# A change to a kernel

A Trainium2 kernel in raw Bass. Each change is traced through the code before it is run; then its result is given, and at the end why.

## The inputs

From the reference program:

~~~python
kernel_name = 'mk_decoder_preln_d1_seqx_r4_23ee3c'
~~~

The reference program's inputs, by name, type and shape:

~~~text
x: float32 [4, 512, 512]
ctx_512: float32 [4, 512, 128]
L0_attn_weight_qkv: float32 [3072, 512]
L0_attn_weight_proj: float32 [512, 2048]
L0_ffn_gate_w: float32 [8, 512]
L0_ffn_w1: float32 [8, 352, 512]
L0_ffn_w2: float32 [8, 352, 512]
L0_ffn_w3: float32 [8, 512, 352]
L0_ffn_sw1: float32 [704, 512]
L0_ffn_sw2: float32 [704, 512]
L0_ffn_sw3: float32 [512, 704]
~~~

## The kernel

This version passes the check below. Parts that the changes do not touch are left out, as marked.

~~~python
from collections import namedtuple
from contextlib import ExitStack
import concourse.bass as bass
from concourse import mybir
P = 128
ALU = mybir.AluOpType
ACT = mybir.ActivationFunctionType
AX_X = mybir.AxisListType.X
F32 = mybir.dt.float32
F32R = mybir.dt.float32r
BF16 = mybir.dt.bfloat16
BATCH, SEQ, HID = 4, 512, 512
TOK_TILES = SEQ // P
TILES = BATCH * TOK_TILES
KC = HID // P
GROUPS, QPG, D = 4, 4, 128
NPROJ = QPG + 2
EPS = 1e-5
MASKED = -3.0e38
ATT_SCALE = float(D) ** -0.5
PROJ_ORDER = [QPG, QPG + 1, 0, 1, 2, 3]
UNITS = QPG * TOK_TILES
class Count:
    def __init__(self, sem, start=0):
        self.sem, self.start, self.n = sem, start, 0
    def mark(self, ins):
        ins.then_inc(self.sem, 1)
        self.n += 1
        return self.start + self.n
# ... lines 30 to 45 stand in the diff
        plan = side_work(b, first, last)
        for s in range(UNITS + (3 if b == BATCH - 1 and last else 0)):
            start = [op for op, at in START_CROSS if at == (b, s)] if last else []
            ops += start[0:1]
# ... lines 50 to 68 stand in the diff
    return op[0] == "turn" or (op[0] == "chain" and op[1] == "vt")
FIRST, MIDDLE, LAST = (True, False), (False, False), (False, True)
STEPS = {place: attention_steps(*place) for place in (FIRST, MIDDLE, LAST)}
N_CHAIN = sum(map(is_chain, STEPS[MIDDLE]))
N_TURN = sum(map(is_turn, STEPS[MIDDLE]))
N_UNIT, N_HEAD, N_QKV, N_SPLIT = BATCH * UNITS, BATCH * QPG, BATCH * NPROJ, NPROJ + QPG
assert N_CHAIN % 2 == 0 and N_TURN % 2 == 0 and N_HEAD % 2 == 0
def walk(place):
    c, t, k = (TOK_TILES, 1, 0) if place == FIRST else (0, 0, 0)
    for op in STEPS[place]:
        yield op, c, t, k
        c += is_chain(op)
# ... lines 81 to 93 stand in the diff
    p = PROJ_ORDER[piece]
    return slice(p * P, (p + 1) * P)
def unit_of(u):
    return u // UNITS % BATCH, u // TOK_TILES % QPG, u % TOK_TILES
def products(pe, dst, pairs):
    for n, (lhs, rhs) in enumerate(pairs):
        last = pe.matmul(dst, lhs, rhs, start=(n == 0), stop=(n == len(pairs) - 1))
    return last
def turned(pe, dst, src, ident):
    return pe.matmul(dst, src, ident, start=True, stop=True, is_transpose=True)
def moments(eng, count, src, st, first, n, s_var):
    for t in range(n):
        tile_moments(eng, count, src, st, first, t)
    gather_moments(eng, count, st, first, n, s_var)
def tile_moments(eng, count, src, st, first, t):
    count.mark(eng.bn_stats(st["stats"][:, first + t, :], src[:, t, :]))
def gather_moments(eng, count, st, first, n, s_var):
    tiles = slice(first, first + n)
    eng.wait_ge(count.sem, count.start + count.n)
    count.mark(eng.memset(st["nt"][:, tiles], 0.0))
    for t in range(first, first + n):
        ready = count.mark(eng.bn_aggr(st["mv"][:, t, :], st["stats"][:, t, :]))
# ... lines 116 to 127 left out
KV, XG, XD = 8, 4, 16
# ... lines 129 to 134 left out
def cross_steps(kv, m_left):
    turns = {0: ("k", 0, 2), 1: ("q", 0, 2), 2: ("m", 1, 0), 4: ("o", 0, -2), 6: ("m", 0, 1), 7: ("q", 1, 2)}
    ops = []
    s_units = iter(range(XG * TOK_TILES))
    for k in range(8):
        units = [("s", next(s_units)) for _ in range(2)] if m_left >= 1 else []
        ops += units[0:1]
        if m_left >= 0:
            ops += [("st", 2 * k + 1), ("st", 2 * k)]
        ops += units[1:]
        if k in turns and (m_left >= turns[k][2] if turns[k][0] != "o" else kv >= 2):
            ops.append(("t",) + turns[k])
        if kv >= 1 and m_left >= -1 and k % 2:
            ops.append(("pv", k // 2))
        ops.append(("end", k))
    return ops
# ... lines 151 to 155 left out
SINCE = [next(d for d in range(1, 17) if BANKS[n - d] == BANKS[n]) for n in range(16)]
# ... lines 157 to 168 left out
TOP = 2
# ... lines 170 to 182 left out
RING = 3
# ... lines 184 to 186 left out
COLUMN = {s: n for n, s in enumerate(BIG_AT + SMALL_AT)}
Step = namedtuple("Step", "x load y opens closes")
def ffn_steps():
# ... lines 190 to 193 left out
    for s in range(N_SLOT):
        for _ in range(2 if COLUMN[s] < N_BIG else 1):
            steps.append(Step(x, 2 + s, x, True, True))
# ... lines 197 to 203 left out
LOAD_FIRST = [min(i for i, s in enumerate(FFN) if s.load == n) for n in range(N_LOAD)]
LOAD_LAST = [max(i for i, s in enumerate(FFN) if s.load == n) for n in range(N_LOAD)]
X_FIRST = [min(i for i, s in enumerate(FFN) if s.x == n) for n in range(N_Y)]
X_LAST = [max(i for i, s in enumerate(FFN) if s.x == n) for n in range(N_Y)]
# ... lines 208 to 222 left out
TURNS = [("g", 0), ("x", 0)] + [("g", t) for t in range(1, EARLY_LOGITS)]
# ... lines 224 to 230 left out
def mixed_before(i):
    plan = {4: 4, 5: 8, 6: 13, 7: 18, 8: 23, 9: 28}
    return plan.get(i - TAIL_AT, 0) if i < N_FFN else TOP * TILES
def over_items(item):
    def batch(b, before, left):
        for kv in range(KV):
            item(b, kv, cross_steps(before + kv, left - kv))
    def run(eng):
# ... lines 239 to 242 left out
        for kv in range(2):
            item(BATCH, kv, cross_steps(KV, -1 - kv))
    return run
def build(nc, x, ctx_in, w_qkv_t, w_proj_t, gate_t, w1_t, w2_t, w3_t, kinds, out):
# ... lines 247 to 254 left out
    with ExitStack() as whole:
# ... lines 256 to 259 left out
        ps = whole.enter_context(nc.psum_tensor("ps", [P, 8, 512], F32))
# ... lines 261 to 277 left out
        s_wp = [sem(f"s_wp{n}") for n in range(NPROJ)]
        s_wo = sem("s_wo")
        s_wh = sem("s_wh")
        s_wl = sem("s_wl")
# ... lines 282 to 286 left out
        s_te = sem("s_te")
# ... lines 288 to 290 left out
        s_g = sem("s_g")
        s_q = sem("s_q")
        s_ql = sem("s_ql")
        s_tl = sem("s_tl")
        s_res = sem("s_res")
        S_BANK, T_BANK, O_BANK, G_BANK = 0, 2, 4, 6
# ... lines 297 to 360 left out
        wh = sba("wh", [P, KC, NPROJ * P], F32R)
        woh = sba("woh", [P, QPG, HID], F32R)
        with ExitStack() as come:
            w_raw = come.enter_context(nc.sbuf_tensor("w_raw", [P, KC, NPROJ * P], F32))
            wo_raw = come.enter_context(nc.sbuf_tensor("wo_raw", [P, QPG, HID], F32))
        wl = sba("wl", [P, KC, NPROJ * P], F32R)
        wol = sba("wol", [P, QPG, HID], F32R)
        qh = sba("qh", [P, QPG, SEQ], F32R)
        ql = sba("ql", [P, QPG, SEQ], F32R)
# ... lines 370 to 374 left out
        pth = sba("pth", [P, 4 * TOK_TILES - 3, P], F32R)
        ptl = sba("ptl", [P, 4 * TOK_TILES - 3, P], F32R)
        probs_all = sba("probs", [P, TOK_TILES * (TOK_TILES + 1) // 2 * P])
        probs = [probs_all[:, i * (i + 1) // 2 * P:(i + 1) * (i + 2) // 2 * P] for i in range(TOK_TILES)]
        ah = sba("ah", [P, QPG, SEQ], F32R)
        with ExitStack() as come:
            staged = come.enter_context(nc.sbuf_tensor("staged", [P, QPG, SEQ], F32))
        al = sba("al", [P, QPG, SEQ], F32R)
# ... lines 383 to 397 left out
        q3 = sbb("q3", [P, 2, 2, SEQ], F32R)
# ... lines 399 to 438 left out
        place = sbc("place", [P, TOP, TILES], mybir.dt.int32)
# ... lines 440 to 458 left out
        before_t = sbc("before_t", [P, P], BF16)
        ones_b = sbc("ones_b", [P, P], BF16)
        gate_s = sbc("gate_s", [P, KC, EXPERTS])
        weights_1 = block_of_weights(1)
        weights = [block_of_weights(0), weights_1, weights_2]
        w12_raw, w3_raw, w12h, w12l, w3h, w3l = ([w[k] for w in weights] for k in range(6))
        pc.close()
        gate_ps = ps[:, LOGIT, 0:EXPERTS * TILES].rearrange("p (t e) -> p t e", t=TILES)
        rank_ps = ps[:, RANK, 0:EXPERTS * (TILES + 1)]
        rows_x = nc.dram_tensor("rows_x", (SORTED, HID), F32).ap()
        rows_y = nc.dram_tensor("rows_y", (SORTED, HID), F32).ap()
        block = whole.enter_context(nc.Block())
        @block.sync
        def _(sp):
            for b in range(BATCH):
                sp.dma_start(res[:, b * TOK_TILES:(b + 1) * TOK_TILES, :], x_v[b]).then_inc(s_x[b], 16)
                if b == 0:
                    for n in range(NPROJ):
                        sp.dma_start(w_raw[:, :, columns(n)], w_v[0][:, :, columns(n)]).then_inc(s_wp[n], 16)
            sp.dma_start(wo_raw[:, :, :], wo_v[0]).then_inc(s_wo, 16)
            for g in range(GROUPS - 1):
# ... lines 480 to 486 stand in the diff
            with sp.Fori(0, BATCH - 1) as b:
                sp.wait_ge(s_kc, 2 * TOK_TILES * b + 2 * TOK_TILES)
                sp.dma_start(ctx_s[:, :, :], ctx_v[b + 1]).then_inc(s_ctx, 16)
            def load_piece(which, load):
                buf = load % RING
                if 2 <= load < 2 + N_SLOT:
                    col = COLUMN[load - 2]
                    block = sp.value_load(slot_i[0:1, col:col + 1], min_val=0, max_val=EXPERTS - 1)
                else:
                    block = EXPERTS + (load if load < 2 else load - 2 - N_SLOT)
                if load >= RING:
                    last = LOAD_LAST[load - RING]
                    if which < 2:
                        sp.wait_ge((s_h1, s_h2)[which], last + 1)
                    else:
                        sp.wait_ge(s_y, last + 1)
                if which < 2:
                    sp.dma_start(w12_raw[buf][:, :, which, :], (w1_v, w2_v)[which][:, :, bass.ds(block * WIDE, WIDE)])\
                        .then_inc(s_wd[which][buf], 16)
                else:
                    sp.dma_start(w3_raw[buf][:, :, :], w3_t[bass.ds(block * WIDE, WC * P), :]
                                 .rearrange("(i p) n -> p i n", p=P)).then_inc(s_wd[which][buf], 16)
# ... lines 509 to 512 left out
            def take_rows(q):
                if q >= 4:
                    sp.wait_ge(s_ft, HEAD_TILES + q - 4 + 1)
                sp.dma_start(mixed[:, q % 4, :], rows_x[row_of(q):row_of(q) + P, :]).then_inc(s_xr[q % 4], 16)
            def keep_rows(q):
                sp.wait_ge(s_ya, q + 1)
                sp.dma_start(rows_y[row_of(q):row_of(q) + P, :], y_s[:, q % Y_RING, :]).then_inc(s_ys[q % Y_RING], 16)
            sp.wait_ge(s_zero, 1)
            sp.dma_start(rows_x.rearrange("(n p) c -> p n c", p=P),
                         w3_raw[0][:, 0:1, :].to_broadcast([P, SORTED // P, HID])).then_inc(s_blank, 16)
            for which in range(2):
                load_piece(which, 0)
            sp.wait_ge(s_blank, 16)
            load_piece(2, 0)
            sp.wait_ge(s_to, ITEMS)
            sp.dma_start(gate_s[:, :, :], gate_v).then_inc(s_gw, 16)
            for which in range(3):
                load_piece(which, 1)
            sp.wait_ge(s_tab, 1)
            sp.wait_ge(s_sort, 16 * TOP * TILES)
            for q in range(2):
                take_rows(q)
            sp.wait_ge(s_ft, HEAD_TILES)
            for which in range(3):
                load_piece(which, 2)
# ... lines 538 to 553 left out
            for b in range(2):
                sp.wait_ge(s_mix, TOP * TOK_TILES * (b + 1))
                sp.dma_start(out_v[b], res[:, b * TOK_TILES:(b + 1) * TOK_TILES, :]).then_inc(s_out, 16)
            for t in range(2 * TOK_TILES, TILES, 2):
                sp.wait_ge(s_yd, t + 2)
                sp.wait_ge(s_mix, TOP * (t + 2))
                sp.dma_start(out_v[t // TOK_TILES][:, t % TOK_TILES:t % TOK_TILES + 2, :], res[:, t:t + 2, :])\
                    .then_inc(s_out, 16)
            sp.wait_ge(s_out, 16 * (2 + TOK_TILES))
        @block.gpsimd
        def _(pool):
# ... lines 565 to 582 left out
            pool.wait_ge(s_q, N_QKV * GROUPS)
# ... lines 584 to 594 left out
            def build_keys(b, part):
# ... lines 596 to 605 left out
                for i in range(TOK_TILES):
                    pool.tensor_tensor(kc[:, i, kvs, :, XD:2 * XD].bitcast(F32R), both[i], kc[:, i, kvs, :, 0:XD],
                                       ALU.subtract).then_inc(s_kc, 1)
            def build_queries(slot, kv, value):
# ... lines 610 to 615 left out
                for i in range(TOK_TILES):
                    pool.tensor_tensor(xq[:, slot, i, :, 2 * XD:3 * XD].bitcast(F32R), src[:, i],
                                       xq[:, slot, i, :, 0:XD], ALU.subtract).then_inc(s_xq, 1)
# ... lines 619 to 621 left out
            def put_maxima(slot, pair, units, value):
# ... lines 623 to 626 left out
                pool.tensor_tensor(xq[:, slot, :, heads, X_ONE + 1].bitcast(F32R), xmax[:, slot % 2, :, heads],
                                   xq[:, slot, :, heads, X_ONE], ALU.subtract).then_inc(s_mq, 1)
# ... lines 629 to 644 left out
            def cross(b, first, last):
                for kv in range(KV):
                    m = KV * b + kv
                    if not (last and kv >= KV - 3):
# ... lines 649 to 653 left out
                    if kv == 3 and not last:
                        power_next(b)
                    if not (last and kv >= KV - 2):
# ... lines 657 to 661 left out
                    if last and 4 <= kv < 7:
                        power(kv - 4, 2 * BATCH + kv - 3)
                    if not (last and kv == KV - 1):
# ... lines 665 to 667 left out
                    if kv in (3, KV - 2) and not last:
# ... lines 669 to 671 left out
                    if not (last and kv == KV - 1):
# ... lines 673 to 710 left out
            for t in range(TILES):
                for r in range(TOP):
                    pool.indirect_dma_start(rows_x, bass.IndirectOffsetOnAxis(ap=place[:, r, t:t + 1], axis=0),
# ... lines 714 to 716 left out
            for n in range(TOP * TILES):
# ... lines 718 to 720 left out
                pool.indirect_dma_start(mixed[:, n % 8, :], None, rows_y,
                                        bass.IndirectOffsetOnAxis(ap=place[:, r, t:t + 1], axis=0))\
                    .then_inc(s_back[n % 8], 16)
        @block.tensor
        def _(pe):
            pe.wait_ge(s_cst, 8)
            def turn_tile(t):
# ... lines 728 to 730 left out
                for c in range(KC):
                    last = turned(pe, ps[:, S_BANK + t % 4, c * P:(c + 1) * P],
                                  staged[:, t % 4, c * P:(c + 1) * P], ident[:, :])
                last.then_inc(s_xt, 1)
            for t in range(TOK_TILES):
                turn_tile(t)
            def project(piece, b, bank):
                toks = slice(b * SEQ, (b + 1) * SEQ)
                products(pe, ps[:, G_BANK + bank, :],
                         [(w[:, c, columns(piece)], xx[:, c, toks])
                          for w, xx in ((wh, xh), (wl, xh), (wh, xl)) for c in range(KC)]).then_inc(s_g, 1)
            def turn_v(bank):
                for t in range(TOK_TILES):
                    last = turned(pe, ps[:, T_BANK + bank, t * P:(t + 1) * P], v_t[:, t * P:(t + 1) * P], ident[:, :])
                last.then_inc(s_t, 1)
            def scores(u):
                b, h, i = unit_of(u)
                w = (i + 1) * P
                pe.matmul(ps[:, S_BANK + u % 2, i * P:w], ident_b[:, :], mask[:, :], start=True, stop=True)
                for q, kk in ((qh, kh), (qh, kl), (ql, kh)):
                    ins = pe.matmul(ps[:, S_BANK + u % 2, 0:w], q[:, h, i * P:w], kk[:, b % 2, 0:w],
                                    start=False, stop=True, skip_group_check=True)
                ins.then_inc(s_s, 1)
            pe.wait_ge(s_xl, TOK_TILES)
            for n, behind in PROLOGUE:
                pe.wait_ge(s_wl, n + 1)
# ... lines 757 to 770 stand in the diff
                if not before:
                    pe.wait_ge(s_ql, lows_of(g, 0))
                elif before[0][0][0] == "out":
# ... lines 774 to 780 stand in the diff
                if kind == "k":
                    pe.wait_ge(s_kc, TOK_TILES)
                elif kind == "q":
                    pe.wait_ge(s_xq, TOK_TILES * (item + 1))
                else:
                    pe.wait_ge(s_mq, 1)
                if n:
                    pe.wait_ge(s_ta, n)
                for i in range(TOK_TILES):
                    src = kc[:, i, item].rearrange("p s c -> p (s c)") if kind == "k" else \
                        xq[:, item, i, 2 * which:2 * which + 2, :].rearrange("p h c -> p (h c)")
                    ins = turned(pe, ps[:, XT, i * P:(i + 1) * P], src, ident[:, :])
                ins.then_inc({"k": s_kt, "q": s_qt, "m": s_mt}[kind], 1)
            def group(g, place):
                for op, c, t, k in walk(place):
                    if op[0] == "first_t":
                        n = FIRST_TURNS.index(op[1:])
                        if n == 0:
                            pe.wait_ge(s_res, TILES * g + (BATCH - 1) * TOK_TILES + 1)
                        turn_first(op[1], op[2], op[3], n)
                    elif op[0] == "first_s":
                        h, i = score_of(op[1])
                        if op[1] == 0:
                            pe.wait_ge(s_ta, len(FIRST_TURNS))
                        if op[1] >= 2:
                            pe.wait_ge(s_xmax, op[1] - 1)
                        pe.matmul(ps[:, G_BANK + op[1] % 2, :], q3[half_of(h), 0, h // 2, i * P:(i + 1) * P],
                                  k3[half_of(h), 0, :], start=True, stop=True).then_inc(s_xs, 1)
# ... lines 809 to 815 stand in the diff
                        pe.wait_ge(s_pn, N_UNIT * g + op[1] + 1)
                        pe.wait_ge(s_tl, turns_done(g, t) - 1)
                        for j in range(op[1] % TOK_TILES + 1):
                            ins = turned(pe, ps[:, T_BANK + (1 + t) % 2, j * P:(j + 1) * P],
                                               probs[op[1] % 4][:, j * P:(j + 1) * P], ident[:, :])
                        ins.then_inc(s_t, 1)
                    elif op[0] == "pv":
                        b, h = op[1] // QPG, op[1] % QPG
                        pe.wait_ge(s_tl, turns_done(g, t))
                        for j in reversed(range(TOK_TILES)):
                            for v, p in ((vh, pth), (vl, pth), (vh, ptl)):
                                ins = pe.matmul(ps[:, O_BANK + h % 2, j * P:], v[:, b % 2, j, :],
                                                p[:, 4 * j:3 * j + TOK_TILES, :].rearrange("p i n -> p (i n)"),
                                                start=(j == TOK_TILES - 1 and (v, p) == (vh, pth)), stop=True,
                                                skip_group_check=True)
                        ins.then_inc(s_pv, 1)
                    elif op[0] == "out":
                        i, b = op[1:]
                        if i == 0:
                            pe.wait_ge(s_al, N_HEAD * g + QPG * (b + 1))
                            pe.wait_ge(s_wl, N_SPLIT * g + (N_SPLIT if b >= 0 else 0))
                            if place == LAST and b == BATCH - 1:
                                pe.wait_ge(s_xmax, XG * TOK_TILES)
                        chain_taken(g, place, c)
                        toks = slice(i * P, (i + 1) * P)
                        products(pe, ps[:, G_BANK + c % 2, :],
                                 [(a[:, h, toks], w[:, h, :])
                                  for a, w in ((ah, woh), (ah, wol), (al, woh)) for h in range(QPG)]).then_inc(s_g, 1)
# ... lines 844 to 854 stand in the diff
            with pe.Fori(1, GROUPS - 1) as g:
                group(g, MIDDLE)
            group(GROUPS - 1, LAST)
            pe.wait_ge(s_res, GROUPS * TILES + 1)
            def cross(b, kv, steps):
                m = KV * b + kv
                now, ahead2 = ("st", 0) in steps, ("t", "k", 0, 2) in steps
                taken = TA_START + TA_ITEM * m
                if isinstance(m, int) and m == ITEMS - 1:
                    taken -= 3
                start = taken
                before_is_result = not now
                for op in steps:
                    if op[0] == "t":
                        kind, which, off = op[1:]
                        if before_is_result:
                            pe.wait_ge(s_od, m - 1 if kind != "o" else m - 2)
                        else:
                            pe.wait_ge(s_ta, taken)
                        before_is_result = kind == "o"
                        taken = taken + (kind != "o")
                        slot = (kv + off) % 4
                        if kind == "k":
# ... lines 878 to 883 left out
                        elif kind in "qm":
                            if kind == "q":
                                pe.wait_ge(s_xq, TOK_TILES * m + 3 * TOK_TILES)
                            else:
                                pe.wait_ge(s_mq, 2 * (m + off) + which + 1)
                            for i in range(TOK_TILES):
                                src = xq[:, slot, i, 2 * which:2 * which + 2, :].rearrange("p h c -> p (h c)")
                                ins = turned(pe, ps[:, XT, i * P:(i + 1) * P], src, ident[:, :])
                            ins.then_inc(s_qt if kind == "q" else s_mt, 1)
# ... lines 893 to 898 left out
                    elif op[0] == "s":
# ... lines 900 to 905 left out
                        pe.matmul(ps[:, XS + BANKS[op[1]], :], q3[half_of(h), (kv + 1) % 2, h // 2, i * P:(i + 1) * P],
# ... lines 907 to 917 left out
                    elif op[0] == "pv":
                        j, before = op[1], (kv - 1) % KV
# ... lines 920 to 924 left out
                        for h in range(XG):
                            ins = pe.matmul(ps[VW * h:VW * (h + 1), XO, :], vx[:, before % 4, j, :],
# ... lines 927 to 930 left out
            turn_first("m", 0, 0, len(FIRST_TURNS))
            turn_first("q", 1, 1, len(FIRST_TURNS) + 1)
            over_items(cross)(pe)
            pe.wait_ge(s_to, ITEMS)
            def bank_of_turn(kind, n):
                at = TURNS.index((kind, n))
                if at >= 2:
                    before, m = TURNS[at - 2]
                    pe.wait_ge(s_gh if before == "g" else s_fl, m + 1)
# ... lines 940 to 1001 left out
            def results(i):
# ... lines 1003 to 1011 left out
                for a, w in ((hh, w3h), (hh, w3l), (hl, w3h)):
                    for k in range(WC):
                        rows = P if k + 1 < WC else ROWS_LAST
                        pairs.append((a[0:rows, i % 2, k, :], w[buf][0:rows, k, :]))
                for m, (lhs, rhs) in enumerate(pairs):
# ... lines 1017 to 1043 left out
        def _(act):
            act.nop().then_inc(s_exp, 1)
            act.nop().then_inc(s_te, 1)
# ... lines 1047 to 1052 left out
            def split_in(n, value):
                act.wait_ge(s_wp[n], value)
                act.copy(wh[:, :, columns(n)], w_raw[:, :, columns(n)]).then_inc(s_wh, 1)
            def take(piece, b, bank):
                name = PROJ_ORDER[piece]
                src = ps[:, G_BANK + bank, :]
                if piece == 0:
                    ins = act.copy(kh[:, b % 2, :], src)
                elif piece == 1:
# ... lines 1062 to 1065 left out
            def exponentials(g, u):
                w = (u % TOK_TILES + 1) * P
                act.wait_ge(s_max, N_UNIT * g + u + 1)
                act.activation(probs[u % 4][:, 0:w], ps[:, S_BANK + u % 2, 0:w], ACT.Exp,
                               bias=nmax[:, u % 4:u % 4 + 1], accum_out=rsum[:, u % 4:u % 4 + 1]).then_inc(s_exp, 1)
            for n in range(NPROJ):
                split_in(n, 16)
            for n, behind in PROLOGUE:
                act.wait_ge(s_g, n + 1)
                take(n, 0, n % 2).then_inc(s_q, 1)
# ... lines 1076 to 1078 left out
            act.copy(vh[:, 0, :, :], ps[:, T_BANK + 1, :].rearrange("p (j d) -> p j d", j=TOK_TILES)).then_inc(s_te, 1)
            exponentials(0, 0)
            def take_turned(kind, which, slot, value):
                act.wait_ge({"k": s_kt, "q": s_qt, "m": s_mt}[kind], value)
                dst = {"k": k3[:, slot, :], "q": q3[:, slot % 2, which, :], "m": q3m[:, which, :]}[kind]
                act.copy(dst, ps[:, XT, :]).then_inc(s_ta, 1)
            def group(g, place):
                for op, c, t, k in walk(place):
                    if op[0] == "first_t":
                        take_turned(op[1], op[2], op[3], op[3] + 1 if op[1] == "k" else 2 * op[3] + op[2] + 1)
                    elif op[0] == "score":
                        exponentials(g, op[1])
                    elif op[0] == "split_out":
# ... lines 1092 to 1094 left out
                    elif op[0] == "split_in":
                        split_in(op[1], 16 * g + 32)
                    elif op[0] == "turn":
                        i = op[1] % TOK_TILES
                        act.wait_ge(s_t, turns_done(g, t))
                        act.copy(pth[:, i:4 * i + 1:3, :],
                                 ps[:, T_BANK + (1 + t) % 2, 0:(i + 1) * P].rearrange("p (j n) -> p j n", n=P))\
                           .then_inc(s_te, 1)
                    elif op[0] == "pv":
                        act.wait_ge(s_pv, N_HEAD * g + op[1] + 1)
                        act.copy(ah[:, op[1] % QPG, :], ps[:, O_BANK + op[1] % 2, :]).then_inc(s_ah, 1)
                    elif op[0] == "chain" and is_chain(op):
                        act.wait_ge(s_g, chains_done(g, c))
                        take(piece_of(op[1]), op[2], c % 2).then_inc(s_q, 1)
                    elif op[0] == "chain":
                        act.wait_ge(s_t, turns_done(g, t))
                        act.copy(vh[:, op[2] % 2, :, :],
                                 ps[:, T_BANK + (1 + t) % 2, :].rearrange("p (j d) -> p j d", j=TOK_TILES))\
                           .then_inc(s_te, 1)
            group(0, FIRST)
            with act.Fori(1, GROUPS - 1) as g:
                group(g, MIDDLE)
            group(GROUPS - 1, LAST)
            take_turned("m", 0, 0, 1)
            take_turned("q", 1, 1, 4)
            def cross(b, kv, steps):
                m = KV * b + kv
                for op in steps:
# ... lines 1123 to 1127 left out
                    elif op[0] == "t" and op[1] != "o":
                        kind, which, off = op[1:]
                        take_turned(kind, which, (kv + off) % 4, m + off + 1 if kind == "k" else 2 * (m + off) + which + 1)
                    elif op == ("pv", TOK_TILES - 1):
# ... lines 1132 to 1146 left out
            def high_w(which, load):
                buf = load % RING
                act.wait_ge(s_wd[which][buf], 16 * (load // RING) + 16)
                if which < 2:
                    act.copy(w12h[buf][:, :, which, :], w12_raw[buf][:, :, which, :])\
                        .then_inc((s_a1, s_a2)[which], 1)
# ... lines 1153 to 1200 left out
        def _(dve):
            dve.nop().then_inc(s_res, 1)
            dve.nop().then_inc(s_tl, 1)
            count = Count(s_dve)
            def low(t):
                dve.wait_ge(s_xh, t + 1)
                cols = slice(t * P, (t + 1) * P)
                dve.tensor_tensor(xl[:, :, cols], ps[:, S_BANK + t % 4, :].rearrange("p (c n) -> p c n", c=KC),
                                  xh[:, :, cols].bitcast(F32), ALU.subtract).then_inc(s_xl, 1)
# ... lines 1210 to 1213 left out
                roots(dve, count, norm, b * TOK_TILES, TOK_TILES, s_pow, b + 1)
            def normal(dst, t):
                return dve.tensor_scalar(dst, res[:, t, :], mv[:, t, 0:1], rstd[:, t:t + 1], ALU.subtract, ALU.mult)
            def turnable(t):
                if t >= 4:
                    dve.wait_ge(s_xt, t - 3)
                normal(staged[:, t % 4, :], t).then_inc(s_xn, 1)
            def low_chain(piece, b, bank, value):
                dve.wait_ge(s_q, value)
                src = ps[:, G_BANK + bank, :]
                if piece == 0:
                    ins = dve.tensor_tensor(kl[:, b % 2, :], src, kh[:, b % 2, :].bitcast(F32), ALU.subtract)
                else:
                    h = PROJ_ORDER[piece]
                    ins = dve.scalar_tensor_tensor(ql[:, h, :], src, ATT_SCALE, qh[:, h, :].bitcast(F32), ALU.mult,
                                                   ALU.subtract)
                ins.then_inc(s_ql, 1)
            def low_values(b, bank, value):
                dve.wait_ge(s_te, value)
                dve.tensor_tensor(vl[:, b % 2, :, :], ps[:, T_BANK + bank, :].rearrange("p (j d) -> p j d", j=TOK_TILES),
                                  vh[:, b % 2, :, :].bitcast(F32), ALU.subtract).then_inc(s_tl, 1)
# ... lines 1235 to 1242 stand in the diff
                    low_chain(3, 0, 1, 4)
            def split(dst, hi, raw, value):
                dve.wait_ge(s_wh, value)
                dve.tensor_tensor(dst, raw, hi.bitcast(F32), ALU.subtract).then_inc(s_wl, 1)
            def split_in(n, value):
                split(wl[:, :, columns(n)], wh[:, :, columns(n)], w_raw[:, :, columns(n)], value)
            moments_of(0)
            roots_of(0)
            lows(0)
            for n in range(NPROJ):
                split_in(n, n + 1)
            low_chain(0, 0, 0, 1)
            moments_of(1)
            for b in range(1, BATCH):
                roots_of(b)
                if b < BATCH - 1:
                    moments_of(b + 1)
                lows(b)
            low_values(0, 1, 2)
            def maxima(g, u):
                w = (u % TOK_TILES + 1) * P
                dve.wait_ge(s_s, N_UNIT * g + u + 1)
                dve.tensor_reduce(nmax[:, u % 4:u % 4 + 1], ps[:, S_BANK + u % 2, 0:w], AX_X, ALU.max,
                                  negate=True).then_inc(s_max, 1)
            def weigh(g, u, count):
                i, w = u % 4, (u % TOK_TILES + 1) * P
                dve.wait_ge(s_exp, N_UNIT * g + u + 2)
                count.seal(dve, dve.reciprocal(rinv[:, i:i + 1], rsum[:, i:i + 1]))
                dve.tensor_scalar(probs[i][:, 0:w], probs[i][:, 0:w], rinv[:, i:i + 1], None, ALU.mult)\
                   .then_inc(s_pn, 1)
            maxima(0, 0)
            res_b = res[:, :, :].rearrange("p (b t) c -> p b t c", b=BATCH)
            def query(b, t):
                dve.tensor_scalar(xn[:, t, :], res_b[:, b, t, :], mv[:, t, 0:1], rstd[:, t:t + 1],
                                  ALU.subtract, ALU.mult).then_inc(s_xn2, 1)
            def queries(b):
                for t in range(TOK_TILES):
                    query(b, t)
            def maximum(m, slot, u, bank):
                h, i = score_of(u)
# ... lines 1283 to 1291 stand in the diff
                        moments(dve, count, res_b[:, 0], norm, 0, TOK_TILES, s_var)
                    elif op[0] == "roots":
                        roots(dve, count, norm, 0, TOK_TILES, s_pow, BATCH + 1)
                    elif op[0] == "queries":
                        dve.wait_ge(s_q, N_QKV * GROUPS)
                        queries(0)
                    elif op[0] == "first_s":
                        maximum(0, 0, op[1], G_BANK + op[1] % 2)
                    if op[0] == "score":
                        maxima(g, op[1])
# ... lines 1302 to 1318 stand in the diff
                    elif op[0] == "split_in":
                        split_in(op[1], N_SPLIT * g + N_SPLIT + op[1] + 1)
                    elif op[0] == "pv":
                        dve.wait_ge(s_ah, N_HEAD * g + op[1] + 1)
                        dve.tensor_tensor(al[:, op[1] % QPG, :], ps[:, O_BANK + op[1] % 2, :],
                                          ah[:, op[1] % QPG, :].bitcast(F32), ALU.subtract).then_inc(s_al, 1)
                    elif op[0] == "out":
                        tile = op[2] % BATCH * TOK_TILES + op[1]
# ... lines 1327 to 1332 stand in the diff
            assert used == N_UNIT
            with dve.Fori(1, GROUPS - 1) as g:
                used = group(g, MIDDLE, N_UNIT * g + base)
            assert used == N_UNIT
            used = group(GROUPS - 1, LAST, N_UNIT * (GROUPS - 1) + base)
            count = Count(s_dve, N_UNIT * (GROUPS - 1) + base + used)
            counts = [count]
            def cross(b, kv, steps):
                m = KV * b + kv
                if kv == 0 and not (isinstance(b, int) and b in (0, BATCH)):
                    counts.append(Count(s_dve, counts[0].start + counts[0].n + X_MARKS * b - X_MARKS))
                count = counts[-1]
                final = isinstance(b, int) and b == BATCH - 1
                pending = None
                def norm_piece(k):
                    if isinstance(b, int) and b == BATCH:
                        return
                    if final:
                        if 2 <= kv < 5 and k % 2:
                            if k == 1:
                                dve.wait_ge(s_to, KV * (kv - 1))
                            tile_moments(dve, count, res_b[:, kv - 2], norm, (kv - 2) * TOK_TILES, k // 2)
# ... lines 1355 to 1396 left out
            def low_x(n):
                dve.wait_ge(s_fh, n + 1)
                dve.tensor_tensor(x_l[:, n % 2], ps[:, TURN + TURNS.index(("x", n)) % 2, :].rearrange("p (c n) -> p c n", c=KC),
                                  x_h[:, n % 2].bitcast(F32), ALU.subtract).then_inc(s_fl, 1)
            def low_w(which, load):
                buf = load % RING
                dve.wait_ge((s_a1, s_a2, s_a3)[which], load + 1)
                if which < 2:
                    lo, hi, raw = w12l[buf][:, :, which, :], w12h[buf][:, :, which, :], w12_raw[buf][:, :, which, :]
                else:
                    lo, hi, raw = w3l[buf][:, :, :], w3h[buf][:, :, :], w3_raw[buf][:, :, :]
                dve.tensor_tensor(lo, raw, hi.bitcast(F32), ALU.subtract).then_inc((s_b1, s_b2, s_b3)[which], 1)
# ... lines 1409 to 1412 left out
            def low_hidden(i):
                dve.wait_ge(s_hh, i + 1)
                dve.tensor_tensor(hl[:, i % 2].rearrange("p k n -> p (k n)"), ps[:, HT, 0:WC * P],
                                  hh[:, i % 2].rearrange("p k n -> p (k n)").bitcast(F32), ALU.subtract).then_inc(s_hl, 1)
# ... lines 1417 to 1435 left out
            def softmax_and_picks():
                dve.wait_ge(s_lg, TILES)
                count.seal(dve, dve.tensor_reduce(gmax[:, :], gate_ps, AX_X, ALU.max))
                dve.tensor_tensor(logit[:, :, :], gate_ps, spread(gmax[:, :]), ALU.subtract).then_inc(s_lb, 1)
# ... lines 1440 to 1454 left out
            def places():
# ... lines 1456 to 1462 left out
                count.seal(dve, dve.tensor_tensor(counts_e[:, 0, :], counts_e[:, 0, :], counts_e[:, 1, :], ALU.subtract))
# ... lines 1464 to 1466 left out
                count.seal(dve, dve.tensor_tensor(begins[:, :, :], ends[:, :, :], counts_e[:, :, :], ALU.subtract))
# ... lines 1468 to 1481 left out
                dve.tensor_copy(place[:, :, :], place_f[:, :, :]).then_inc(s_place, 1)
            def slots():
# ... lines 1484 to 1495 left out
                count.seal(dve, dve.scalar_tensor_tensor(small, small, float(EXPERTS), free_f[:, :], ALU.subtract, ALU.mult))
# ... lines 1497 to 1502 left out
            for which in range(2):
                low_w(which, 0)
# ... lines 1505 to 1539 left out
def kernel(x, ctx_512, L0_attn_weight_qkv, L0_attn_weight_proj, L0_ffn_gate_w, L0_ffn_w1, L0_ffn_w2, L0_ffn_w3,
# ... lines 1541 to 1568 left out
    args = [nc.dram_tensor(f"in_{n}", a.shape, mybir.dt.from_np(a.dtype), kind="ExternalInput").ap()
            for n, a in arrays.items()]
    out = nc.dram_tensor("out", (BATCH, SEQ, HID), F32, kind="ExternalOutput").ap()
# ... lines 1572 to 1574 left out
~~~

## The check

Each version is built for the chip and then run in the instruction-level simulator with its race detector on. The run must end, and the outputs must be finite and agree with the reference within bounds. A version can fail by a data race, a semaphore race, a deadlock, NaN or inf, wrong values, a read of memory that it has not written, or a refusal by the build. The simulator fills memory that was never written with NaN and refuses most reads of bytes that still belong to an earlier tile.

## Change 1, to the kernel above

~~~diff
--- before.py
+++ after.py
@@ -30,16 +30,16 @@
     def seal(self, eng, ins):
         eng.wait_ge(self.sem, self.mark(ins))
 def side_work(b, first, last):
-    plan = {6: ["k"], 7: ["v"], 8: ["q0"], 10: ["q1"], 11: ["vt"], 12: ["q2"], 14: ["q3"]}
+    plan = {1: ["q3"], 7: ["k"], 9: ["v"], 11: ["q0"], 12: ["vt"], 13: ["q1"], 15: ["q2"]}
     if b == BATCH - 1 and last:
-        plan = {18: ["y0", "y1", "y2", "y3"]}
+        plan = {1: ["q3"], 18: ["y0", "y1", "y2", "y3"]}
     if b > 0 or not first:
-        plan[2], plan[3], plan[4] = ["y0"], ["y1"], ["y2", "y3"]
+        plan[3], plan[4], plan[5] = ["y0"], ["y1", "y2"], ["y3"]
     return plan
 FIRST_TURNS = [("k", 0, 0), ("q", 0, 0), ("q", 1, 0), ("k", 0, 1), ("q", 0, 1)]
 START_CROSS = ([(("moments",), (2, 6)), (("roots",), (2, 8)), (("queries",), (3, 2))]
-               + [(("first_t", kind, which, item), (3, 5 + n // 2)) for n, (kind, which, item) in enumerate(FIRST_TURNS)]
-               + [(("first_s", u), (3, 9 + u // 2)) for u in range(16)])
+               + [(("first_t", kind, which, item), (3, 8 + n // 2)) for n, (kind, which, item) in enumerate(FIRST_TURNS)]
+               + [(("first_s", u), (3, 10 + u // 2)) for u in range(16)])
 def attention_steps(first, last):
     ops = []
     for b in range(BATCH):
@@ -50,19 +50,20 @@
             score, done = b * UNITS + s + 1, b * UNITS + s - 1
             if s < UNITS and score < BATCH * UNITS + (not last):
                 ops.append(("score", score))
-            if b == 0 and UNITS // 2 <= s < UNITS // 2 + QPG:
-                ops.append(("split_out", s - UNITS // 2))
-            if b == BATCH - 1 and s < NPROJ and not last:
-                ops.append(("split_in", s))
-            ops += [("chain", c, (b + 1) % BATCH) for c in plan.get(s, []) if c[0] != "y"]
+            if b == 0 and 10 <= s < 10 + QPG:
+                ops.append(("split_out", s - 10))
+            if b == BATCH - 1 and 2 <= s < 2 + NPROJ and not last:
+                ops.append(("split_in", s - 2))
+            ops += [("chain", c, b if c == "q3" else (b + 1) % BATCH) for c in plan.get(s, []) if c[0] != "y"]
+            ops += [("out", int(c[1]), b if s > UNITS else b - 1) for c in plan.get(s, []) if c[0] == "y"]
             if s <= UNITS + 1 and done % TOK_TILES == 0 and (done >= TOK_TILES or not first):
                 ops.append(("pv", done // TOK_TILES - 1))
             if s <= UNITS and (done >= 0 or not first):
                 ops.append(("turn", done))
-            ops += [("out", int(c[1]), b if s > UNITS else b - 1) for c in plan.get(s, []) if c[0] == "y"]
             ops += start[1:]
     return ops
-PROLOGUE = [(0, ()), (1, ()), (2, range(4, 8)), (3, ()), (4, range(8, 12)), (5, range(12, 16))]
+PROLOGUE = [(0, ()), (1, ()), (2, range(4, 8)), (3, ()), (4, range(8, 16))]
+N_PRE = len(PROLOGUE)
 def is_chain(op):
     return op[0] == "out" or (op[0] == "chain" and op[1] != "vt")
 def is_turn(op):
@@ -81,13 +82,16 @@
         t += is_turn(op)
         k += is_chain(op) and op[0] == "chain"
 def chains_done(g, c):
-    return NPROJ - TOK_TILES + N_CHAIN * g + c + 1
+    return N_PRE - TOK_TILES + N_CHAIN * g + c + 1
 def turns_done(g, t):
     return N_TURN * g + t + 1
 def lows_of(g, k):
-    return (NPROJ - 1) * (1 + BATCH * g + k // NPROJ) + k % NPROJ - (k % NPROJ > 1)
+    return N_PRE - 1 + (NPROJ - 1) * (BATCH * g + k // NPROJ) + k % NPROJ - (k % NPROJ > 2)
+def head_ready(g, b, h):
+    return lows_of(g, NPROJ * b + 1 if h == QPG - 1 else NPROJ * (b - 1) + 4 + h)
 def last_use(piece):
-    return [c for op, c, t, k in walk(MIDDLE) if op[0] == "chain" and op[2] == BATCH - 1 and is_chain(op)][piece]
+    return next(c for op, c, t, k in walk(MIDDLE) if op[0] == "chain" and op[2] == BATCH - 1 and is_chain(op)
+                and piece_of(op[1]) == piece)
 def piece_of(name):
     return {"k": 0, "v": 1}[name] if name in "kv" else 2 + int(name[1:])
 def columns(piece):
@@ -480,7 +484,7 @@
                 for n in range(NPROJ):
                     sp.wait_ge(s_g, chains_done(g, last_use(n)))
                     sp.dma_start(w_raw[:, :, columns(n)], w_v[g + 1][:, :, columns(n)]).then_inc(s_wp[n], 16)
-                sp.wait_ge(s_g, chains_done(g + 1, TOK_TILES - 1))
+                sp.wait_ge(s_g, chains_done(g + 1, TOK_TILES))
                 sp.dma_start(wo_raw[:, :, :], wo_v[g + 1]).then_inc(s_wo, 16)
             sp.wait_ge(s_q, N_QKV * GROUPS)
             sp.dma_start(ctx_s[:, :, :], ctx_v[0]).then_inc(s_ctx, 16)
@@ -757,14 +761,14 @@
                 if n == 3:
                     pe.wait_ge(s_q, 2)
                 elif n >= 2:
-                    pe.wait_ge(s_ql, lows_of(0, n - 1 - NPROJ))
+                    pe.wait_ge(s_ql, n // 2)
                 project(n, 0, n % 2)
                 for t in behind:
                     turn_tile(t)
             pe.wait_ge(s_xl, TILES)
             pe.wait_ge(s_q, 2)
             turn_v(1)
-            pe.wait_ge(s_ql, lows_of(0, 3 - NPROJ))
+            pe.wait_ge(s_ql, head_ready(0, 0, 0))
             scores(0)
             def chain_taken(g, place, c):
                 before = [(op, k) for op, n, t, k in walk(place) if is_chain(op) and n == c - 2]
@@ -774,7 +778,7 @@
                     i, b = before[0][0][1:]
                     pe.wait_ge(s_res, TILES * g + b * TOK_TILES + i + 2)
                 elif before[0][0][1] == "v":
-                    pe.wait_ge(s_q, N_QKV * g + NPROJ + before[0][1] + 1)
+                    pe.wait_ge(s_q, N_QKV * g + N_PRE + before[0][1] + 1)
                 else:
                     pe.wait_ge(s_ql, lows_of(g, before[0][1] + 1))
             def turn_first(kind, which, item, n):
@@ -809,7 +813,7 @@
                     elif op[0] == "score":
                         u = op[1]
                         if u % TOK_TILES == 0:
-                            pe.wait_ge(s_ql, lows_of(g, NPROJ * (u // UNITS - 1) + 3 + unit_of(u)[1]))
+                            pe.wait_ge(s_ql, head_ready(g, u // UNITS, unit_of(u)[1]))
                         pe.wait_ge(s_exp, N_UNIT * g + u)
                         scores(u)
                     elif op[0] == "turn":
@@ -844,11 +848,11 @@
                     elif is_chain(op):
                         n = piece_of(op[1])
                         if op[2] == 0:
-                            pe.wait_ge(s_wl, N_SPLIT * g + N_SPLIT + n + 1)
+                            pe.wait_ge(s_wl, N_SPLIT * g + (NPROJ if op[1] == "q3" else N_SPLIT + n + 1))
                         chain_taken(g, place, c)
                         project(n, op[2], c % 2)
                     elif op[0] == "chain":
-                        pe.wait_ge(s_q, NPROJ + N_QKV * g + k - 1)
+                        pe.wait_ge(s_q, N_PRE + N_QKV * g + k - 1)
                         pe.wait_ge(s_tl, turns_done(g, t) - 1)
                         turn_v((1 + t) % 2)
             group(0, FIRST)
@@ -1235,8 +1239,8 @@
             def lows(b):
                 for t in range(b * TOK_TILES, (b + 1) * TOK_TILES):
                     turnable(t)
-                if b:
-                    low_chain(b + 1 + (b > 1), 0, (b + 1 + (b > 1)) % 2, b + 2 + (b > 1))
+                if b in (1, 2):
+                    low_chain(2 * b, 0, 0, 2 * b + 1)
                 for t in range(b * TOK_TILES, (b + 1) * TOK_TILES):
                     low(t)
                 if b == 1:
@@ -1283,9 +1287,27 @@
                 dve.wait_ge(s_xs, 16 * m + u + 1)
                 dve.tensor_reduce(xmax[:, slot, i, h:h + 1], ps[:, bank, :], AX_X, ALU.max,
                                   negate=True).then_inc(s_xmax, 1)
+            def low_turned(g, op, t):
+                if op[0] == "turn":
+                    i = op[1] % TOK_TILES
+                    dve.wait_ge(s_te, turns_done(g, t) + 1)
+                    dve.tensor_tensor(ptl[:, i:4 * i + 1:3, :],
+                                      ps[:, T_BANK + (1 + t) % 2, 0:(i + 1) * P].rearrange("p (j n) -> p j n", n=P),
+                                      pth[:, i:4 * i + 1:3, :].bitcast(F32), ALU.subtract).then_inc(s_tl, 1)
+                else:
+                    low_values(op[2], (1 + t) % 2, turns_done(g, t) + 1)
+            def last_turns(place):
+                turns = []
+                for op, c, t, k in walk(place):
+                    if op[0] == "score":
+                        turns = []
+                    if is_turn(op):
+                        turns.append((op, t))
+                return turns
             def group(g, place, base):
                 count = Count(s_dve, base)
                 weighed = 0
+                lag = [] if place == FIRST else [(op, t - N_TURN) for op, t in last_turns(MIDDLE)]
                 for op, c, t, k in walk(place):
                     if op[0] == "moments":
                         dve.wait_ge(s_res, TILES * g + TOK_TILES + 1)
@@ -1302,17 +1324,17 @@
                     if op[0] == "score" or (op[0] == "turn" and op[1] >= weighed):
                         weigh(g, weighed, count)
                         weighed += 1
+                    if lag and (op[0] in ("score", "pv") or (op[0] == "turn" and op[1] >= N_UNIT - 2)):
+                        for turn in lag:
+                            low_turned(g, *turn)
+                        lag = []
                     if op[0] == "turn":
-                        i = op[1] % TOK_TILES
-                        dve.wait_ge(s_te, turns_done(g, t) + 1)
-                        dve.tensor_tensor(ptl[:, i:4 * i + 1:3, :],
-                                          ps[:, T_BANK + (1 + t) % 2, 0:(i + 1) * P].rearrange("p (j n) -> p j n", n=P),
-                                          pth[:, i:4 * i + 1:3, :].bitcast(F32), ALU.subtract).then_inc(s_tl, 1)
+                        lag.append((op, t))
                     elif op[0] == "chain" and is_chain(op):
                         if op[1] != "v":
-                            low_chain(piece_of(op[1]), op[2], c % 2, N_QKV * g + NPROJ + k + 1)
+                            low_chain(piece_of(op[1]), op[2], c % 2, N_QKV * g + N_PRE + k + 1)
                     elif op[0] == "chain":
-                        low_values(op[2], (1 + t) % 2, turns_done(g, t) + 1)
+                        lag.append((op, t))
                     elif op[0] == "split_out":
                         split(wol[:, op[1], :], woh[:, op[1], :], wo_raw[:, op[1], :],
                               N_SPLIT * g + NPROJ + op[1] + 1)
@@ -1327,6 +1349,9 @@
                         dve.wait_ge(s_g, chains_done(g, c))
                         dve.tensor_tensor(res[:, tile, :], ps[:, G_BANK + c % 2, :], res[:, tile, :], ALU.add)\
                            .then_inc(s_res, 1)
+                if place == LAST:
+                    for turn in lag:
+                        low_turned(g, *turn)
                 return count.n
             base = count.n
             used = group(0, FIRST, base)
~~~

### Trace

1. Diff in order.
 - `side_work`: q3 moves to step 1 of its own batch; k, v, q0, vt, q1, q2 go to 7, 9, 11, 12, 13, 15; y to 3, 4, 4, 5.
 - `START_CROSS`: first_t from (3,8), first_s from (3,10).
 - `attention_steps`: split_out at 10..13, split_in at 2..7, outs ahead of pv and turn.
 - `PROLOGUE`: five projections; `N_PRE` is 5.
 - `chains_done`, `lows_of`, `head_ready`, `last_use`: thresholds on s_g and s_ql.
 - sync: wo_raw waits for chain index 4.
 - PE: waits on s_ql, s_q, s_wl.
 - DVE: prologue lows of q0 and q2; ptl and vl subtractions are held in `lag` (T banks 2 and 3, s_te, s_tl).

2. Chain counts. MIDDLE has 10 chains per batch, so N_CHAIN is 40; turns are 64 + 4 = 68. FIRST lacks four y, so it has 36 chains at c = 4..39. PE makes 5 prologue increments of s_g, and c = 4 is the sixth: 5 - 4 + 4 + 1 = 6. Group 1, c = 0 gives 42, after 5 + 36 = 41. For s_q the total is 5 + 24*3 + 19 = 96, since LAST has 6+6+6+1 projections. N_QKV*GROUPS is also 96, so the later users are released.

3. Lows. Order per batch is q3, k, v, q0, q1, q2. `lows_of(g,k)` gives offsets 0,1,2,2,3,4 for residues 0..5, skipping v. `head_ready(0,0,0)` uses k = -2: 4 - 5 + 4 - 1 = 2, namely k and q0. h=1 gives 3, h=2 gives 4, and h=3 gives `lows_of(0,1)` = 5, the q3 made at step 1. Unit 12 is scored at step 11, after it in PE order. Score 64 uses k = 22 and counts the next group's k and q0. The counts match.

4. Prologue, searched for a cycle. n=2 waits s_ql 1. n=4 waits s_ql 2, which is the low of q0 on bank 6. DVE gives it in lows(1): `low_chain(2 * b, 0, 0, 2 * b + 1)` waits s_q 3. After that come low(4..7) and piece 3 at s_q 4; PE has turned tiles 4..7 and projected n=3 by then. In lows(2), piece 4 waits s_q 5, and PE projects n=4 before turning 8..15. Tile 12 needs DVE's lows(2) to finish and turnable(12), which needs s_xt 9. No cycle in the printed lines. ACT's copies behind each projection are left out; their visible loop shares PROLOGUE.

5. Does c = 4 collide with n = 4, both on bank 6? `chain_taken` finds no c = 2 in FIRST and waits `lows_of(0,0)` = 4, which includes the low of q2 on that bank. c = 5 uses bank 7 with the same wait, covering n = 3. At a group start c = 0 and c = 1 wait for all earlier lows, covering q1 and q2 of the previous group. v as predecessor waits 24g + 5 + k + 1, the ACT take. Banks are ordered.

6. qh and ql are single-buffered by head. q3 of batch b is projected at step 1; the previous batch's unit 15 was scored at its step 14. ACT waits s_g, and the Trainium skill's TensorE page states that matmuls complete in program order, so those reads ended. q0 at 11, q1 at 13, q2 at 15 follow scoring steps 2, 6 and 10. k goes to the other kh half. vt at step 12 has k = 6b+4 and waits 5 + 24g + 6b + 3, the take of v.

7. Weights. w_raw's stack closes before wl is allocated, so they may share bytes; the stricter reading is tested. `last_use(5)` finds q3 of batch 3, step 1, so reload of piece 5 follows the last read of the old wh and wl. split_in(5) is at step 7, after q3, with no cycle. The other pieces' last uses lie in batch 2. Next group's q3 waits 10g + 6: six at start, and 6 + 10g after g groups. For wo_raw, chain 0 is now q3 and y3 is chain 4, hence `TOK_TILES`. split_out begins at step 10, beyond y3 at step 5, so DMA can be released in time. Outs with b >= 0 wait 10g + 10 = 6 + 10g + 4.

8. Can pv of head 0 overwrite ah while y3 reads it? Both sit at step 5. The y line now precedes pv, so s_pv follows the out products and ACT's ah write is safe; al follows s_ah. y0 at step 3 waits s_al for head 3, whose pv is at step 1. LAST's final outs are at step 18, after pv 15 at 17.

9. Lag at an ordinary step. The low of turn t brings s_tl to t+2 (nop plus initial v). PE's turn t waits 68g+t, the low of t-2; pv waits the low of t-1. Could DVE hold back a low that PE awaits? DVE flushes at the step's leading score, after maxima(score u) and weigh(u-1). Those need scores already issued on PE and exp(u-1) from the previous step. PE's pv comes after that score, so there is no cycle. At step 12 lag holds vt and turn; that turn needs only the low before vt, flushed at the leading score. Step 13's score flushes both.

10. Does late reading break pth, ptl or a T bank? Next PE use of the bank waits s_tl for t-2. pth[i] is rewritten four turns later, after those waits. ptl of the next head's i = 0 waits s_te, hence s_t, hence the PE turn issued after pv. ACT on turn t and DVE on t-1 use different banks; on the same t DVE waits s_te. O banks: the low awaited by pv follows DVE's previous pv operation in its strict FIFO, so the reader two heads back completed too.

11. Group edges. After the last score of MIDDLE, only turn 62 is left, t = 67. FIRST starts at t = 1 and has 67 turns, so its last is also 67. The next group carries t = -1: bank (1-1)%2 = 0, same as 68%2; wait 68g + 1, the right s_te. The first operation is score 1, which flushes it before turn -1. In LAST, scores end at step 14. turn 62 flushes 61, turn 63 weighs 63 and flushes 62, and pv 15 flushes 63. PE turn 63 needs 61 and pv needs 63; both are available. `used` is 63 + 1 = 64 units.

12. Cross start. q3 is at (3,1); queries at (3,2) wait s_q 96, which ACT can reach first. roots stay at (2,8), with s_pow from pool lines left out. Had that power stood after pool's s_q wait, the old order would have blocked too, as its q3 came at step 14. first_t 0 waits 16g + 13, covering all outs through (3,5). Five turns land at 8,8,9,9,10; at (3,10) the turn is first and first_s 0 follows. first_s 15 is at (3,17), and outs at 18 wait s_xmax 16. Allocation of the later buffers is left out, but s_q 96 still implies every projection has finished.

13. No fault found. The riskiest new access is the delayed DVE read of the T bank with its ptl write; `pe.wait_ge(s_tl, turns_done(g, t) - 1)` and pv's s_tl wait order it, and the flush at each score keeps those waits live. Left-out aliases and ACT lines leave some doubt. The forecast is a pass.

Verdict before the run: it passes the check (chance of passing: 88 in 100).

### Result

The version passed the check. It also gave the right result on a Trainium2 chip.

## Why change 1 passed

A near version failed with a data race:

~~~text
RaceCondition: Single-core race (core 0)
WRITE(wo_raw) without proper synchronization with prior op READ(wol) which is PE instruction #1275, but this WRITE is only synchronized with PE instructions through #1262. The current op is SDMA packets on HWDGE queue of SP (qSPDynamicHW) engines 0,1,2,3,4,5,6,7,8,9,10,11,12,13,14,15 (#17 on engine 0).
Prior Instruction I-4393 :  PE Matmult out=[dt.float32@ps_set+3072:[[4096, 128], [1, 512]]] in=[dt.float32r@wol_set:[[2048, 128], [1, 512]], dt.float32r@ah_set+384:[[2048, 128], [1, 128]]] start_tensor_calc=False stop_tensor_calc=False tile_size=(128, 128) tile_position=(0, 0) 
[cut]
~~~

From that version to this one:

~~~diff
--- before.py
+++ after.py
@@ -485,5 +485,5 @@
                     sp.wait_ge(s_g, chains_done(g, last_use(n)))
                     sp.dma_start(w_raw[:, :, columns(n)], w_v[g + 1][:, :, columns(n)]).then_inc(s_wp[n], 16)
-                sp.wait_ge(s_g, chains_done(g + 1, TOK_TILES - 1))
+                sp.wait_ge(s_g, chains_done(g + 1, TOK_TILES))
                 sp.dma_start(wo_raw[:, :, :], wo_v[g + 1]).then_inc(s_wo, 16)
             sp.wait_ge(s_q, N_QKV * GROUPS)
@@ -1325,5 +1325,5 @@
                         weigh(g, weighed, count)
                         weighed += 1
-                    if op[0] == "score" and lag:
+                    if lag and (op[0] in ("score", "pv") or (op[0] == "turn" and op[1] >= N_UNIT - 2)):
                         for turn in lag:
                             low_turned(g, *turn)
~~~

The weak place is the reload of the output weights. `wo_raw` lives on a stack that closes before `wol` is allocated, and the race message confirms that a `wo_raw` write hits bytes read as `wol`.

`side_work` now puts q3 at step 1, ahead of the four outs. In a MIDDLE or LAST batch the chains are therefore q3 = 0, y0 = 1, y1 = 2, y2 = 3, y3 = 4. The near version waited for `chains_done(g + 1, TOK_TILES - 1)`. For g = 0 that is 5 - 4 + 40 + 3 + 1 = 45, which is y2. This version waits for `chains_done(g + 1, TOK_TILES)`, 46, which is y3.

The message names y3. Offset 3072 is 6 * 512, bank `G_BANK + c % 2` with c even, and `ah_set+384` is token tile i = 3. In the kernel before the change the four outs were chains 0 to 3, so index 3 protected these bytes.

The rule comes from the code and the message: the DMA must wait for the last matmul that reads the shared bytes.

The second differing line adds flushes of `lag` at pv and at turns 62 and 63. In LAST no score follows step 14. With score-only flushing, PE's turn 63 would wait for the low of 61 while DVE, still holding that low, waits at `first_s` 13 for a product that PE issues after turn 63, likely a hang (no run shows it; the near version's report is the race).

The trace in hindsight. Step 7 decided it: it took the two stacks as sharing bytes and counted "y3 is chain 4, hence `TOK_TILES`", exactly the line the near version lacks. Step 11 closed the flush at the end of LAST.

One statement is false. Step 11 says "`used` is 63 + 1 = 64 units" of LAST. 64 is the number of weigh marks. LAST's `used` is `count.n`, which also takes the moments marks, at least 4 `bn_stats`, 1 `memset` and 4 `bn_aggr`, so at least 73. The asserts apply only to FIRST and MIDDLE, so nothing fails.

Step 4 left ACT's copies behind each projection, step 12 the pool's power lines and later allocations, as left out. The passing run and the right result on the chip settle those doubts for this version.

To carry over. When a reordering inserts a chain ahead of the ones a DMA's semaphore threshold counts, recompute which chain that index now names, and check it against the last reader of every buffer that shares the DMA's destination bytes.
